# A change to a kernel

A Trainium2 kernel in raw Bass. Each change is traced through the code before it is run; then its result is given, and at the end why.

## The inputs

From the reference program:

~~~python
kernel_name = 'mk_xattn_ffn_d2_seqx_r4_53aaa3'
~~~

The reference program's inputs, by name, type and shape:

~~~text
x: float32 [4, 512, 256]
ctx_1024: float32 [4, 64, 256]
mask_1x1xSxS2_ik1: int32 [1, 1, 512, 64]
L0_xattn_tab_g: float32 [256]
L0_xattn_tab_b: float32 [256]
L0_xattn_vid_g: float32 [256]
L0_xattn_vid_b: float32 [256]
L0_xattn_Wq: float32 [256, 768]
L0_xattn_Wk: float32 [256, 768]
L0_xattn_Wv: float32 [256, 768]
L0_xattn_q_g: float32 [768]
L0_xattn_q_b: float32 [768]
L0_xattn_k_g: float32 [768]
L0_xattn_k_b: float32 [768]
L0_xattn_Wo: float32 [768, 256]
L0_xattn_bo: float32 [256]
L0_ffn_w1_w: float32 [1024, 256]
L0_ffn_w1_s: float32 [1024]
L0_ffn_w2_w: float32 [1024, 256]
L0_ffn_w2_s: float32 [1024]
L0_ffn_h1_w: float32 [1024, 1024]
L0_ffn_h1_s: float32 [1024]
L0_ffn_h2_w: float32 [1024, 1024]
L0_ffn_h2_s: float32 [1024]
L0_ffn_w3_w: float32 [256, 1024]
L0_ffn_w3_s: float32 [256]
L1_xattn_Wq: float32 [256, 256]
L1_xattn_bq: float32 [256]
L1_xattn_Wk: float32 [256, 256]
L1_xattn_bk: float32 [256]
L1_xattn_Wv: float32 [256, 256]
L1_xattn_bv: float32 [256]
L1_xattn_Wo: float32 [256, 256]
L1_xattn_bo: float32 [256]
L1_ffn_gate_w: float32 [256, 8]
L1_ffn_gate_b: float32 [8]
L1_ffn_w1: float32 [8, 256, 1024]
L1_ffn_b1: float32 [8, 1024]
L1_ffn_w2: float32 [8, 1024, 256]
L1_ffn_b2: float32 [8, 256]
~~~

## The kernel

This version passes the check below. Parts that the changes do not touch are left out, as marked.

~~~python
from contextlib import ExitStack
import numpy as np
import concourse.bass as bass
from concourse import mybir
F32 = mybir.dt.float32
F32R = mybir.dt.float32r
BF16 = mybir.dt.bfloat16
I32 = mybir.dt.int32
U32 = mybir.dt.uint32
ALU = mybir.AluOpType
ACT = mybir.ActivationFunctionType
AX = mybir.AxisListType
P = 128
B, S, D = 4, 512, 256
KEYS = 64
ROWS = B * KEYS
TT = S // P
NT = B * TT
# ... lines 19 to 29 left out
HID = 1024
KH = HID // P
# ... lines 32 to 58 left out
class Order:
    def __init__(self, eng, sem, turn=None, per_turn=0):
        self.eng, self.sem, self.turn, self.per_turn, self.n = eng, sem, turn, per_turn, 0
    def mark(self, ins):
        ins.then_inc(self.sem, 1)
        self.n += 1
    def join(self):
        if self.turn is None:
            self.eng.wait_ge(self.sem, self.n)
        else:
            after(self.eng, self.sem, self.turn, self.per_turn, self.n)
    def step(self, ins):
        self.mark(ins)
        self.join()
    def end(self):
        assert self.n == self.per_turn, (self.n, self.per_turn)
def build(nc, x, ctxt, mask, cols_d, rows_d, const_d, wk0_d, wv0_d, wq0_d, wo0_d, wk1_d, wv1_d, wq1_d, wo1_d,
          fw1_d, fw2_d, fh1_d, fh2_d, fw3_d, gate_w_d, ew1_d, ew2_d, eb2_d, rows_d2, ffn_copy, out):
    top = ExitStack()
    with top:
# ... lines 79 to 83 left out
        x_res = at("x_res", [P, NT, D], 0)
        const = at("const", [P, NCONST], 16)
        cols = at("cols", [P, NCOLS], 20)
        stats = at("stats", [P, NT + 4, 12], 20.3125)
        mean_var = at("mean_var", [P, NT + 4, 2], 21.25)
# ... lines 89 to 109 left out
        fw1 = at("fw1", [P, KD, HID], 37.5)
        fw2 = at("fw2", [P, KD, HID], 45.5)
        fh1 = at("fh1", [P, KH, HID], 53.5)
        fw3 = at("fw3", [P, KH, D], 85.5)
        fh2 = at("fh2", [P, KH, HID], 93.5)
# ... lines 115 to 141 left out
        f_ha = [at("f_ha_" + n, [P, KH, S], kb, F32R) for n, kb in (("hi", 125.5), ("lo", 141.5))]
# ... lines 143 to 200 left out
        ps = top.enter_context(nc.psum_tensor("ps", [P, 8, 512], F32))
        def con(name, n):
            return const[:, CONST_AT[name]:CONST_AT[name] + n]
        def col(name, i=0):
            return cols[:, COLS[name] + i:COLS[name] + i + 1]
        def row(name, n=D):
            return rows[:, ROW_AT[name]:ROW_AT[name] + n]
        ident = con("ident", P)
        x_tiles = x.rearrange("b (j p) d -> p (b j) d", p=P)
        out_rows = out.rearrange("b s d -> (b s) d")
        ld_small, ld_wq, ld_wk, ld_wv, ld_wo, ld_kv, ld_attn, ld_ffn, ld_h2 = (sem(n) for n in (
            "ld_small", "ld_wq", "ld_wk", "ld_wv", "ld_wo", "ld_kv", "ld_attn", "ld_ffn", "ld_h2"))
        ld_x = [sem(f"ld_x{b}") for b in range(B)]
        ffn_copied = sem("ffn_copied")
        loop_sems = []
        def loop_sem(name):
            loop_sems.append(sem(name))
            return loop_sems[-1]
        f_in = loop_sem("f_in")
        shift_own, shift_ready = sem("shift_own"), sem("shift_ready")
        f_tp_full, f_x_hi, f_x_lo, f_mm_full, f_act_out, f_up_taken, f_split, f_y_taken, f_var, f_norm, f_dve = (
            loop_sem("f_" + n) for n in ("tp_full", "x_hi", "x_lo", "mm_full", "act_out", "up_taken", "split",
                                         "y_taken", "var", "norm", "dve"))
        f_bits_sum, f_bits_or, f_checked = (sem("f_" + n) for n in ("bits_sum", "bits_or", "checked"))
        f_check_own = [sem(f"f_check_own{c}") for c in range(2)]
        e_tp_full, e_xT, e_up_full, e_h, e_down_full, e_sum, e_y_out = (
            sem("e_" + n) for n in ("tp_full", "xT", "up_full", "h", "down_full", "sum", "y_out"))
        ld_ew, rows_stored = sem("ld_ew"), sem("rows_stored")
        e_stored, e_gathered, e_w1, e_b2 = (
            [sem(f"e_{n}{u}") for u in range(TURN)] for n in ("stored", "gathered", "w1", "b2"))
        def moments(order, i, chunks):
            nc.vector.nop(nofuse=True)
            for c, chunk in enumerate(chunks):
                order.mark(nc.vector.bn_stats(stats[:, i, 6 * c:6 * c + 6], chunk))
# ... lines 235 to 240 stand in the diff
            return nc.gpsimd.tensor_tensor(rstd[:, i:i + n], var_eps[:, i:i + n], con("minus_half", n), ALU.pow)
        def center_scale(dst, src, i):
            return nc.vector.tensor_scalar(dst, src, mean_var[:, i, 0:1], rstd[:, i:i + 1], ALU.subtract, ALU.mult)
        def bit_steps(order, c, weights):
            bits = any_bits[c]
            pieces = []
            for w in weights:
                flat = w[:].bitcast(I32).rearrange("p k n -> p (k n)")
                pieces += [flat[:, n:n + BITS] for n in range(0, flat.shape[1], BITS)]
            so_far = pieces[0]
            for piece in pieces[1:]:
                order.step(nc.vector.tensor_tensor(bits[:], so_far, piece, ALU.bitwise_or))
                so_far = bits[:]
                yield
            n = BITS
            while n > P:
                n //= 2
                order.step(nc.vector.tensor_tensor(bits[:, 0:n], bits[:, 0:n], bits[:, n:2 * n], ALU.bitwise_or))
                yield
            order.step(nc.vector.tensor_scalar(bits[:, 0:n], bits[:, 0:n], 0xFFF, None, ALU.bitwise_and))
            nc.vector.tensor_reduce(weight_bits_f[:, c:c + 1], bits[:, 0:n], AX.X, ALU.max).then_inc(f_bits_or, 1)
            yield
        def all_partitions_bits(pe, c, bank):
            pe.wait_ge(f_bits_or, c + 1)
            nc.tensor.matmul(ps[:, bank, 0:1], con("ones", P), weight_bits_f[:, c:c + 1], start=True, stop=True)\
                .then_inc(f_bits_sum, 1)
        def take_bits(dve, c, bank):
            dve.wait_ge(f_bits_sum, c + 1)
            nc.vector.tensor_copy(inexact[:, c:c + 1], ps[:, bank, 0:1]).then_inc(f_checked, 1)
        def normalise(pool, dst, batch, done, done_turn, per_turn, first, src=x_res):
            def wide(ap):
                return ap.unsqueeze(2).broadcast_to([P, TT, D])
            pool.nop(nofuse=True)
            pool.tensor_tensor(dst, src[:, bass.ts(batch, TT), :], wide(mean_all[:, bass.ts(batch, TT)]),
                               ALU.subtract).then_inc(done, 1)
            after(pool, done, done_turn, per_turn, first + 1)
# ... lines 277 to 284 left out
        a_xvar, a_shift, a_z, a_x_full, a_x_out, a_y_full, a_prod, a_v_full, a_q_var, a_q_rstd, a_s_full, \
            a_s_taken, a_sub, a_exp, a_inv, a_prob, a_pT_full, a_pT_out, a_o_full, a_o_taken, a_bo, a_var, \
# ... lines 287 to 290 left out
        LAST = B - 1
# ... lines 292 to 297 left out
        def batch(b):
            return slice(b * TT, (b + 1) * TT)
        def head_half(h):
            return slice(h * DH0, (h + 1) * DH0)
        def attn0_sync(sp):
# ... lines 303 to 306 left out
            sp.dma_start(x_res[:, batch(0), :], x_tiles[:, batch(0), :]).then_inc(ld_x[0], 16)
            sp.dma_start(wv0[:], wv0_d).then_inc(ld_wv, 16)
            sp.dma_start(wo0[:], wo0_d).then_inc(ld_wo, 16)
            sp.dma_start(x_res[:, batch(1), :], x_tiles[:, batch(1), :]).then_inc(ld_x[1], 16)
# ... lines 311 to 314 left out
            for b in range(2, B):
                sp.dma_start(x_res[:, batch(b), :], x_tiles[:, batch(b), :]).then_inc(ld_x[b], 16)
# ... lines 317 to 322 left out
            for dst, src in zip((fw1, fw2, fh1, fw3), ffn_copy):
                sp.dma_start(dst[:], src).then_inc(ld_ffn, 16)
        def attn0_gpsimd(pool):
            def shift(b):
# ... lines 327 to 329 left out
                pool.tensor_tensor(shift_out[:, batch(b)], mean_var[:, batch(b), 0], rstd[:, batch(b)], ALU.mult)\
# ... lines 331 to 339 left out
            def add_bias(b):
                if b == 0:
                    pool.wait_ge(ld_kv, 64)
                pool.wait_ge(a_z, TT * (b + 1))
                tiles = x_res[:, batch(b), :]
                pool.tensor_tensor(tiles, tiles, row("bo0").unsqueeze(1).broadcast_to([P, TT, D]), ALU.add)\
                    .then_inc(a_bo, 1)
# ... lines 347 to 351 left out
            def keep(b):
                pool.wait_ge(a_var, TT * (b + 1))
                pool.tensor_tensor(rstd_all[:, batch(b)], var_eps[:, batch(b)], con("minus_half", TT), ALU.pow)\
                    .then_inc(a_norm, 1)
                pool.tensor_copy(mean_all[:, batch(b)], mean_var[:, batch(b), 0]).then_inc(a_norm, 1)
            for s in loop_sems:
                pool.sem_inc(s, 1)
            pool.sem_inc(f_y_taken, TT - 1)
            pool.wait_ge(ld_small, 48)
            pool.wait_ge(p_var, 1)
            rstd_pow(NT, 2).then_inc(p_rstd, 1)
            pool.wait_ge(p_cols, 1)
            pool.tensor_copy(qb_wide[:], scaled[:, PAIRS:2 * PAIRS].unsqueeze(2).broadcast_to([P, PAIRS, P]))\
                .then_inc(p_qb, 1)
            pool.wait_ge(p_mean, 1)
            for h in range(2):
                half = slice(h * PAIRS // 2, (h + 1) * PAIRS // 2)
                pool.tensor_tensor(wq0[:, half, :], wq0[:, half, :],
                                   w_mean[:].unsqueeze(1).broadcast_to([P, PAIRS // 2, D]), ALU.subtract)\
                    .then_inc(p_center, 1)
            shift(0)
            for r in range(2):
                pool.wait_ge(p_var, 2 + r)
                rstd_pow(NT + 2 + r).then_inc(p_rstd, 1)
            query_rstd(0)
            for b in range(B):
                if b < LAST:
                    shift(b + 1)
                else:
                    pool.wait_ge(a_norm, 2)
                    pool.wait_ge(a_x_full, KD * B)
                    normalise(pool, x_in[:], 0, f_in, 0, 2, 0)
                for j in range(TT):
                    divide(b, j)
                if b < LAST:
                    query_rstd(b + 1)
                if b:
                    keep(b - 1)
                add_bias(b)
            keep(LAST)
        def attn0_tensor(pe):
            def columns(b):
                pe.wait_ge(a_z, TT * (b + 1))
                if b >= 2:
                    pe.wait_ge(a_pT_out, PAIRS * (b - 1))
                for k in range(KD):
                    for j in range(TT):
                        ins = nc.tensor.transpose(ps[:, k, j * P:(j + 1) * P], x_in[:, j, k * P:(k + 1) * P], ident)
                    ins.then_inc(a_x_full, 1)
            def squares(b):
                pe.wait_ge(a_x_out, KD * (b + 1))
                for c in range(KD):
                    for k in range(KD):
                        ins = nc.tensor.matmul(ps[:, c, :], gram[:, k, c * P:(c + 1) * P], a_xT[:, k, :],
                                               start=(k == 0), stop=(k == KD - 1))
                    ins.then_inc(a_y_full, 1)
            def variances(b):
                pe.wait_ge(a_prod, KD * (b + 1))
                for j in range(TT):
                    for k in range(KD):
                        ins = nc.tensor.matmul(ps[:, 0, j:j + 1], a_sq[:, k, j * P:(j + 1) * P], con("ones", 1),
                                               start=(k == 0), stop=(k == KD - 1))
                ins.then_inc(a_v_full, 1)
            def half_scores(b, j, h):
                for k in range(KD):
                    ins = nc.tensor.matmul(ps[:, 2 + 2 * (j % 2) + h, 0:HALF], a_xT[:, k, j * P:(j + 1) * P],
                                           m_all[:, b, k, h * HALF:(h + 1) * HALF],
                                           start=(k == 0), stop=(k == KD - 1))
                return ins
            def scores(b, j):
                n = b * TT + j
                if n >= 2:
                    pe.wait_ge(a_s_taken, n - 1)
                half_scores(b, j, 0)
                half_scores(b, j, 1).then_inc(a_s_full, 1)
            def probabilities(b, first):
                if first == 0:
# ... lines 429 to 431 left out
                for g in range(first, first + 2):
# ... lines 433 to 449 left out
            def output(b, j):
# ... lines 451 to 453 left out
                elif j == 0:
# ... lines 455 to 458 left out
                if n >= 2:
                    pe.wait_ge(a_o_taken, n - 1)
# ... lines 461 to 636 left out
        def attn0_scalar(act):
            def rows_in(b):
# ... lines 639 to 641 left out
                for j in range(TT):
                    t = b * TT + j
                    nc.scalar.activation(x_in[:, j, :], x_res[:, t, :], ACT.Identity, scale=rstd[:, t:t + 1],
# ... lines 645 to 655 left out
            def probabilities(b, first):
                for g in range(first, first + 2):
# ... lines 658 to 733 left out
            for j in range(TT):
                act.wait_ge(a_pT_full, PAIRS * LAST + j + 1)
                act.wait_ge(a_o_full, TT * (LAST - 1) + j + 1)
                tokens = slice(j * P, (j + 1) * P)
                nc.scalar.activation(a_pT[:, 0:TT, tokens], ps[:, 2 * (j % 2), :].rearrange("p (g n) -> p g n", n=P),
                                     ACT.Identity)
                nc.scalar.activation(a_pT[:, TT:PAIRS, tokens],
                                     ps[:, 2 * (j % 2) + 1, 0:(PAIRS - TT) * P].rearrange("p (g n) -> p g n", n=P),
                                     ACT.Identity).then_inc(a_pT_out, 1)
        def attn0_vector(dve):
            order = Order(dve, p_dve)
            def x_stats(b):
                dve.wait_ge(ld_x[b], 16)
                for t in range(b * TT, (b + 1) * TT):
                    order.mark(nc.vector.bn_stats(stats[:, t, 0:6], x_res[:, t, :]))
                order.join()
                for t in range(b * TT, (b + 1) * TT):
                    order.mark(nc.vector.bn_aggr(mean_var[:, t, :], stats[:, t, 0:6]))
                order.join()
                nc.vector.tensor_scalar(var_eps[:, batch(b)], mean_var[:, batch(b), 1], 1.0 + EPS, EPS * EPS,
# ... lines 754 to 761 left out
                dve.wait_ge(a_v_full, b + 1)
                if b:
                    dve.wait_ge(a_q_rstd, b)
                nc.vector.tensor_scalar(q_var[:], ps[:, 0, 0:TT], 1.0 / INNER, EPS, ALU.mult, ALU.add)\
                    .then_inc(a_q_var, 1)
            def subtract_max(b, j):
                n = b * TT + j
                dve.wait_ge(a_s_full, n + 1)
                dve.wait_ge(a_q_rstd, b + 1)
                if b >= 2 and j == 0:
                    dve.wait_ge(a_pT_full, PAIRS * (b - 1))
                tok = a_tok[:, b % 2, j, :]
                nc.vector.scalar_tensor_tensor(
                    tok.rearrange("p (h n) -> p h n", h=2), ps[:, 2 + 2 * (j % 2):4 + 2 * (j % 2), 0:HALF],
                    q_rstd[:, j:j + 1], c_all[:, b, :].rearrange("p (h n) -> p h n", h=2), ALU.mult, ALU.add)\
                    .then_inc(a_s_taken, 1)
                dve.wait_ge(a_s_taken, n + 1)
                heads = tok.rearrange("p (n k) -> p n k", k=KEYS)
                top_ = head_max[:, j, 0:H0]
                order.step(nc.vector.tensor_reduce(top_, heads, AX.X, ALU.max))
                nc.vector.tensor_tensor(heads, heads, top_.unsqueeze(2).broadcast_to([P, H0, KEYS]), ALU.subtract)\
                    .then_inc(a_sub, 1)
            def invert_sum(b, j):
                dve.wait_ge(a_exp, TT * b + j + 1)
                if b:
                    dve.wait_ge(a_prob, TT * (b - 1) + j + 1)
                sums = head_sum[:, j, 0:H0]
                order.step(nc.vector.tensor_reduce(
                    sums, a_tok[:, b % 2, j, :].rearrange("p (n k) -> p n k", k=KEYS), AX.X, ALU.add))
                nc.vector.reciprocal(sums, sums).then_inc(a_inv, 1)
            def residual(b, j):
                n = b * TT + j
                dve.wait_ge(a_o_full, n + 1)
                if j == 0:
# ... lines 796 to 804 stand in the diff
            add_eps(NT, 2).then_inc(p_var, 1)
            nc.vector.tensor_scalar_mul(scaled[:, 0:2 * PAIRS], cols[:, COLS["q_g"]:COLS["q_g"] + 2 * PAIRS],
                                        DH0 ** -0.5).then_inc(p_cols, 1)
            nc.vector.tensor_scalar_mul(scaled[:, 2 * PAIRS:], cols[:, COLS["bq"]:COLS["bq"] + KD], DH1 ** -0.5)
            dve.wait_ge(p_cols, 1)
            for i, name in enumerate(("k_g", "k_b")):
                nc.vector.tensor_tensor(kq_cols[:, i * PAIRS:(i + 1) * PAIRS], cols[:, COLS[name]:COLS[name] + PAIRS],
                                        scaled[:, 0:PAIRS], ALU.mult).then_inc(p_cols, 1)
            dve.wait_ge(p_rstd, 1)
            for i in range(2):
                center_scale(ctx_norm[:, i, :], c_raw[:, i, :], NT + i).then_inc(p_norm, 1)
            dve.wait_ge(p_gram, 1)
            nc.vector.tensor_scalar(w_mean[:], ps[:, 3, 0:D], 1.0 / INNER, None, ALU.mult).then_inc(p_mean, 1)
            x_stats(0)
            for r in range(2):
                dve.wait_ge(p_k_full, r + 1)
                moments(order, NT + 2 + r, [ps[:, 4 + 2 * r + h, 0:HALF] for h in range(2)])
                add_eps(NT + 2 + r).then_inc(p_var, 1)
            for r in range(2):
                dve.wait_ge(p_rstd, 2 + r)
                center_scale(k_norm[:, r, :].rearrange("p (h n) -> p h n", h=2),
                             ps[:, 4 + 2 * r:6 + 2 * r, 0:HALF], NT + 2 + r).then_inc(p_norm, 1)
            for g in range(PAIRS):
                dve.wait_ge(p_kn_full, g // 2 + 1)
                dve.wait_ge(p_kq, 2 * (g // 2 + 1))
                nc.vector.tensor_scalar(kT[:, g, :], ps[:, 4 + g // 2, g % 2 * ROWS:(g % 2 + 1) * ROWS],
                                        col("k_g", g), col("k_b", g), ALU.mult, ALU.add).then_inc(p_kT, 1)
            products(0)
            for g in range(PAIRS):
                dve.wait_ge(p_m_full, g + 1)
                nc.vector.tensor_copy(m_all[:, :, :, (2 * g + 1) * KEYS:(2 * g + 2) * KEYS],
                                      ps[:, M_BANKS[g % 2][1], :].rearrange("p (c b k) -> p b c k", c=KD, b=B))\
                    .then_inc(p_odd, 1)
            for i in range(PAIRS // 2):
                dve.wait_ge(p_c_full, i + 1)
                dst = c_all[:].rearrange("p b (g h k) -> p g b h k", g=PAIRS, h=2)
                nc.vector.tensor_copy(dst[:, 2 * i:2 * i + 2, :, 1, :],
                                      ps[:, 6, :].rearrange("p (g b k) -> p g b k", g=2, b=B)).then_inc(p_odd, 1)
            query_var(0)
            dve.wait_ge(p_even, PAIRS + PAIRS // 2)
            dve.wait_ge(p_odd, PAIRS + PAIRS // 2)
            subtract_max(0, 0)
            x_stats(1)
            subtract_max(0, 1)
            invert_sum(0, 0)
            dve.wait_ge(ld_kv, 64)
            order.step(nc.vector.tensor_copy(keep_f[:], mask_i[:].unsqueeze(2).broadcast_to([P, TT, 2, KEYS])))
            nc.vector.tensor_scalar(keep_f[:], keep_f[:], 0.0, None, ALU.not_equal).then_inc(p_mask, 1)
            for r in range(2):
                half = slice(r * KEYS, (r + 1) * KEYS)
                nc.vector.tensor_copy(each_key[half], ident[half, half].unsqueeze(1).broadcast_to([KEYS, G1, KEYS]))\
                    .then_inc(p_mask, 1)
            subtract_max(0, 2)
            invert_sum(0, 1)
            subtract_max(0, 3)
            invert_sum(0, 2)
            invert_sum(0, 3)
            dve.wait_ge(ld_kv, 64)
            for b in range(B):
                dve.wait_ge(p_unit, ACT_UNITS + 1 + b // 2)
                bank = UNIT_BANKS[(ACT_UNITS + b // 2) % len(UNIT_BANKS)]
                nc.vector.tensor_tensor(v1[:, b, :], ps[:, bank, b % 2 * D:(b % 2 + 1) * D], row("bv"), ALU.add)\
                    .then_inc(p_v1, 1)
            dve.wait_ge(p_last, 1)
            nc.vector.tensor_scalar(fillT[:], ps[:, UNIT_BANKS[(ACT_UNITS + 2) % len(UNIT_BANKS)], :], -1.0, MASKED,
# ... lines 870 to 876 stand in the diff
                subtract_max(b, 1)
                invert_sum(b, 0)
                subtract_max(b, 2)
                invert_sum(b, 1)
                residual(b - 1, 0)
                subtract_max(b, 3)
                residual(b - 1, 1)
                invert_sum(b, 2)
                residual(b - 1, 2)
                invert_sum(b, 3)
                products(b + 1)
                if b >= 2:
# ... lines 889 to 894 stand in the diff
            subtract_max(LAST, 0)
            subtract_max(LAST, 1)
            invert_sum(LAST, 0)
            subtract_max(LAST, 2)
            invert_sum(LAST, 1)
            subtract_max(LAST, 3)
            invert_sum(LAST, 2)
            residual(LAST - 1, 0)
            residual(LAST - 1, 1)
            invert_sum(LAST, 3)
            ffn_split(dve, 0, 4)
            residual(LAST - 1, 2)
            next(steps, None)
# ... lines 908 to 919 stand in the diff
                                    ALU.pow).then_inc(norm, 1)
            pool.tensor_copy(mean_all[:, bass.ts(turn, TT)], mean_var[:, 0:TT, 0]).then_inc(norm, 1)
        def ring_bank(n):
            return 2 + n % RING
        def ring_free(pe, turn, n):
            n -= RING
            if n < 0:
                if n >= -TT:
                    after(pe, f_y_taken, turn, TT, n + TT)
            elif n < 2 * KH:
                after(pe, *((f_up_taken, turn, KH) if n % 2 else (f_act_out, turn, F_HID)), n // 2 + 1)
            else:
                after(pe, f_act_out, turn, F_HID, KH + n - 2 * KH + 1)
        F_MM = 4 * KH + TT
        RANK_AT, RANK_BANK = 2 * TT * E, (4, 5, 1, 5)
        LATE = 2
        g_act, g_own, g_end, hot_ready, expert_ready, token_ready, bf_ready, rank_full, lo_ready, hi_ready, \
            place_token, place_tile, place_full, weight_hot, weight_full, weight_ready, g_sub = (sem(n) for n in (
                "g_act", "g_own", "g_end", "hot_ready", "expert_ready", "token_ready", "bf_ready", "rank_full",
                "lo_ready", "hi_ready", "place_token", "place_tile", "place_full", "weight_hot", "weight_full",
                "weight_ready", "g_sub"))
        c_z, c_x_full, c_x_out, c_q_full, c_q_out, c_s_full, c_sub, c_exp, c_inv, c_prob, c_pT_full, c_pT_even, c_pT_odd, \
            c_pv_full, c_pv_out, c_wo_full, c_wo_taken, c_keys, c_values, c_bo, c_var, c_norm, c_shift, c_xn, c_s_own, \
            c_r_own, g_tp, g_out, g_mm, g_logits, c_xn_last = (sem(n) for n in (
                "c_z", "c_x_full", "c_x_out", "c_q_full", "c_q_out", "c_s_full", "c_sub", "c_exp", "c_inv", "c_prob",
                "c_pT_full", "c_pT_even", "c_pT_odd", "c_pv_full", "c_pv_out", "c_wo_full", "c_wo_taken", "c_keys",
                "c_values", "c_bo", "c_var", "c_norm", "c_shift", "c_xn", "c_s_own", "c_r_own", "g_tp", "g_out", "g_mm",
                "g_logits", "c_xn_last"))
        PAIR_EVEN = PAIRS1 // 2
        def first_or(buffers, b):
            return buffers[0] if b == 0 else buffers[1 + b % (len(buffers) - 1)]
        def ffn_columns(pe, b, bank):
            after(pe, f_in, b, 2, 2)
# ... lines 953 to 964 left out
        def ffn_sync(sp):
            sp.wait_ge(a_o_full, NT)
            sp.wait_ge(f_bits_or, 1)
            sp.dma_start(fh2[:], ffn_copy[4]).then_inc(ld_h2, 16)
        def ffn_gpsimd(pool):
            for i in range(B):
# ... lines 971 to 977 left out
                tiles = slice(i * TT, (i + 1) * TT)
# ... lines 979 to 984 left out
        def ffn_tensor(pe):
            def product(exact, out, w, x, w_at, x_at, signal, swap=False):
                n = w.shape[1]
                def passes(one_pass):
                    for k in range(n):
                        ins = step(one_pass, out, w, x, w_at, x_at, k, swap)
                    ins.then_inc(signal, 1)
                with pe.If(exact == 0):
                    passes(True)
                with pe.Else():
                    passes(False)
# ... lines 996 to 1004 left out
            def two_products(exact, outs, w, x, w_ats, x_ats, signal, ready, swap=False):
                def passes(one_pass):
                    for k in range(KH - LATE):
                        ready(k)
                        step(one_pass, outs[0], w, x, w_ats[0], x_ats[0], k, swap)
                    for k in range(KH - LATE):
                        step(one_pass, outs[1], w, x, w_ats[1], x_ats[1], k, swap)
                    for k in range(KH - LATE, KH):
                        ready(k)
                        ins = step(one_pass, outs[0], w, x, w_ats[0], x_ats[0], k, swap)
                    ins.then_inc(signal, 1)
                    for k in range(KH - LATE, KH):
                        ins = step(one_pass, outs[1], w, x, w_ats[1], x_ats[1], k, swap)
                    ins.then_inc(signal, 1)
                with pe.If(exact == 0):
                    passes(True)
                with pe.Else():
                    passes(False)
            pe.wait_ge(f_checked, 1)
            first, second = pe.value_load(inexact[0:1, 0:1]), None
            for i in range(B):
                after(pe, f_x_lo, i, KD, KD)
                for o in range(KH):
                    for n, w in ((2 * o, fw1), (2 * o + 1, fw2)):
                        ring_free(pe, i, n)
                        if i == 0 and n == 4:
                            pe.wait_ge(a_o_taken, NT)
                        product(first, ps[:, ring_bank(n), :], w, f_xT, slice(o * P, (o + 1) * P),
                                slice(0, S), f_mm_full)
                for at_, w, src in ((2 * KH, fh1, f_ha), (3 * KH, fh2, f_hb)):
                    if w is fh2 and i == 0:
                        all_partitions_bits(pe, 1, 0)
                        pe.wait_ge(f_checked, 2)
                        second = pe.value_load(inexact[0:1, 1:2])
                    flag = first if w is fh1 else second
                    parts = [slice(o * P, (o + 1) * P) for o in range(KH)]
                    ring_free(pe, i, at_)
                    ring_free(pe, i, at_ + 1)
                    two_products(flag, [ps[:, ring_bank(at_ + o), :] for o in range(2)], w, src, parts[0:2],
                                 [slice(0, S)] * 2, f_mm_full,
                                 lambda k: after(pe, f_split, i, F_HID, at_ - 2 * KH + k + 1))
                    for o in range(2, KH):
                        ring_free(pe, i, at_ + o)
                        product(flag, ps[:, ring_bank(at_ + o), :], w, src, parts[o], slice(0, S), f_mm_full)
                        if w is fh2 and i == LAST and o == 3:
                            after(pe, f_in, B, 2, 2)
                            attn1_columns(pe, 0)
                        if w is fh2 and i == LAST and o == 5:
                            attn1_queries(pe, 0)
                if i + 1 < B:
                    ffn_columns(pe, i + 1, 0)
# ... lines 1056 to 1067 stand in the diff
                for m in range(F_HID):
                    o = m % KH
                    n = 2 * o if m < KH else m + KH
                    after(act, f_mm_full, i, F_MM, n + 1)
                    after(act, f_split, i, F_HID, max(m - 2, 0))
                    nc.scalar.activation(f_raw[:, m % 3, :], ps[:, ring_bank(n), :],
                                         ACT.Silu if m < KH else ACT.Gelu,
                                         scale=col(("w1_s", "h1_s", "h2_s")[m // KH], o)).then_inc(f_act_out, 1)
                    if i == LAST and m == 2 * KH + 3:
                        attn1_columns_out(act, 0)
                    if i == LAST and m == 2 * KH + 5:
                        attn1_queries_out(act, 0)
        def ffn_vector(dve):
            for i in range(B):
                order = Order(dve, f_dve, i, F_HID + 3 * TT)
                for m in range(F_HID):
                    o = m % KH
                    raw = f_raw[:, m % 3, :]
                    if m < KH:
                        after(dve, f_mm_full, i, F_MM, 2 * o + 2)
                        after(dve, f_act_out, i, F_HID, m + 1)
                        nc.vector.scalar_tensor_tensor(raw, ps[:, ring_bank(2 * o + 1), :], col("w2_s", o), raw,
                                                       ALU.mult, ALU.mult).then_inc(f_up_taken, 1)
                        after(dve, f_up_taken, i, KH, o + 1)
                    else:
                        after(dve, f_act_out, i, F_HID, m + 1)
                    hi, lo = (part[:, o, :] for part in (f_hb if m // KH == 1 else f_ha))
                    order.step(nc.vector.tensor_copy(hi, raw))
# ... lines 1096 to 1102 stand in the diff
                if i + 1 < B:
                    ffn_split(dve, i + 1, 0)
                for j in range(TT):
                    after(dve, f_mm_full, i, F_MM, 4 * KH + j + 1)
                    x_tile = x_res[:, i * TT + j, :]
                    nc.vector.tensor_tensor(f_tmp[:, j % 2, :], ps[:, ring_bank(4 * KH + j), 0:D], row("s3"), ALU.mult)\
                        .then_inc(f_y_taken, 1)
                    after(dve, f_y_taken, i, TT, TT - 1 + j + 1)
                    if j == 0:
                        after(dve, f_norm, i, 2, 0)
                    order.step(nc.vector.tensor_tensor(x_tile, x_tile, f_tmp[:, j % 2, :], ALU.add))
                    moments(order, j, [x_tile])
                    add_eps(j).then_inc(f_var, 1)
                order.end()
        def attn1_columns(pe, b):
            if b:
                pe.wait_ge(c_z, TT * b)
            if b >= 3:
                pe.wait_ge(c_pv_out, NG1 * (b - 2))
            for k in range(KD):
                for j in range(TT):
                    ins = nc.tensor.transpose(ps[:, k, j * P:(j + 1) * P], x_in[:, j, k * P:(k + 1) * P], ident)
                ins.then_inc(c_x_full, 1)
        def attn1_queries(pe, b):
            pe.wait_ge(c_x_out, KD * (b + 1))
            for o in range(NG1):
                for k in range(KD):
                    ins = nc.tensor.matmul(ps[:, o, :], wq1[:, k, o * P:(o + 1) * P], first_or(c_xT, b)[:, k, :],
                                           start=(k == 0), stop=(k == KD - 1))
                ins.then_inc(c_q_full, 1)
        def attn1_columns_out(act, b):
            for k in range(KD):
                act.wait_ge(c_x_full, KD * b + k + 1)
# ... lines 1136 to 1141 left out
        def attn1_sync(sp):
# ... lines 1143 to 1145 left out
            for b in range(B):
                tiles = slice(b * TT, (b + 1) * TT)
                sp.wait_ge(c_wo_taken, TT * (b + 1))
                sp.dma_start(rows_at[:, tiles, D:2 * D], x_res[:, tiles, :]).then_inc(rows_stored, 16)
# ... lines 1150 to 1164 left out
        def attn1_gpsimd(pool):
# ... lines 1166 to 1175 left out
            def add_bias(b):
                if b:
                    pool.wait_ge(c_z, TT * b)
                tiles = x_res[:, b * TT:(b + 1) * TT, :]
                pool.tensor_tensor(tiles, tiles, row("bo1").unsqueeze(1).broadcast_to([P, TT, D]), ALU.add)\
                    .then_inc(c_bo, 1)
# ... lines 1182 to 1186 left out
            def rows_scale(b):
                tiles = slice(b * TT, (b + 1) * TT)
                pool.wait_ge(c_var, TT * (b + 1))
                rstd_pow(b * TT, TT).then_inc(c_norm, 1)
                pool.wait_ge(c_norm, b + 1)
                pool.tensor_tensor(shift_out[:, tiles], mean_var[:, tiles, 0], rstd[:, tiles], ALU.mult)\
# ... lines 1193 to 1195 left out
            for b in range(B):
                if 1 <= b < LAST:
                    attn1_keys(pool, b + 1)
                add_bias(b)
                values(b)
                if b == 0:
                    for dst, name in ((g_before, "before"), (g_ones, "ones")):
                        pool.tensor_copy(dst[:], con(name, P)).then_inc(bf_ready, 1)
                    for first in (g_first_i, *g_first):
                        pool.memset(first[:, 0:E], 0.0).then_inc(bf_ready, 1)
# ... lines 1206 to 1210 left out
            for j in range(TT):
                pool.wait_ge(c_var, TT * LAST + j + 1)
                rstd_pow(TT * LAST + j).then_inc(c_norm, 1)
        def attn1_tensor(pe):
            def scores(b, j):
# ... lines 1216 to 1225 left out
                halves = [(ps[:, 2 + 2 * (j % 2) + r, :], slice(r * KEYS, (r + 1) * KEYS)) for r in range(2)]
# ... lines 1227 to 1235 left out
            def probabilities(b, first, n):
                if first == 0:
# ... lines 1238 to 1240 left out
                for m in range(first, first + n):
# ... lines 1242 to 1258 left out
            def project(b, j):
# ... lines 1260 to 1262 left out
                if n >= 2:
                    pe.wait_ge(c_wo_taken, n - 1)
# ... lines 1265 to 1382 left out
        def attn1_scalar(act):
# ... lines 1384 to 1386 left out
            def rows_in(b):
                act.wait_ge(shift_ready, b + 1)
                act.wait_ge(c_x_full, KD * b)
                for j in range(TT):
                    t = b * TT + j
                    nc.scalar.activation(x_in[:, j, :], x_res[:, t, :], ACT.Identity, scale=rstd_all[:, t:t + 1],
                                         bias=shift_in[:, t:t + 1]).then_inc(c_z, 1)
            def rows_out(b, first=0, n=TT):
                act.wait_ge(c_shift, 2 * (b + 1))
                for t in range(b * TT + first, b * TT + first + n):
                    nc.scalar.activation(xn_e[:, t, :], x_res[:, t, :], ACT.Identity, scale=rstd[:, t:t + 1],
                                         bias=shift_out[:, t:t + 1]).then_inc(c_xn, 1)
            def probabilities(b, first, n):
                for m in range(first, first + n):
# ... lines 1401 to 1454 left out
        def choose(order, b):
            tiles = slice(b * TT, (b + 1) * TT)
# ... lines 1457 to 1464 left out
        def token_rank(order, b):
            tiles = slice(b * TT, (b + 1) * TT)
            ranks = ps[:, RANK_BANK[b], RANK_AT:RANK_AT + TT * E].rearrange("p (t e) -> p t e", e=E)
            order.eng.wait_ge(hot_ready, b + 1)
            order.step(nc.vector.tensor_tensor(g_slot[:, tiles, :], ranks, g_hot[:, tiles, :], ALU.mult))
            order.step(nc.vector.tensor_reduce(g_slotf[:, tiles], g_slot[:, tiles, :], AX.X, ALU.add))
            order.step(nc.vector.tensor_copy(g_slot_i[:, tiles], g_slotf[:, tiles]))
            order.mark(nc.vector.tensor_scalar(g_hi[:, tiles], g_slot_i[:, tiles], 7, None, ALU.logical_shift_right))
            order.step(nc.vector.tensor_scalar(g_lo[:, tiles], g_slot_i[:, tiles], P - 1, None, ALU.bitwise_and))
        def spread_ranks(b):
            tiles = slice(b * TT, (b + 1) * TT)
            nc.vector.tensor_tensor(g_lo_hot[:, tiles, :], g_lo[:, tiles].unsqueeze(2).broadcast_to([P, TT, P]),
                                    con("count", P).unsqueeze(1).broadcast_to([P, TT, P]), ALU.is_equal)\
                .then_inc(lo_ready, 1)
        def attn1_vector(dve):
            s_order = Order(dve, c_s_own)
            r_order = Order(dve, c_r_own)
            def subtract_max(b, j):
                dve.wait_ge(c_s_full, TT * b + j + 1)
                if b >= 2:
                    dve.wait_ge(c_pT_full, PAIRS1 * (b - 1))
                logits = ps[:, 2 + 2 * (j % 2):4 + 2 * (j % 2), :].rearrange("p o (g k) -> p (o g) k", k=KEYS)
                top_ = head_max[:, j, :]
                s_order.step(nc.vector.tensor_reduce(top_, logits, AX.X, ALU.max))
                nc.vector.tensor_tensor(c_tok[b % 2][:, j], logits, top_.unsqueeze(2).broadcast_to([P, H1, KEYS]),
                                        ALU.subtract).then_inc(c_sub, 1)
            def invert_sum(b, j):
                dve.wait_ge(c_exp, TT * b + j + 1)
                if b:
                    dve.wait_ge(c_prob, TT * (b - 1) + j + 1)
                sums = head_sum[:, j, :]
                s_order.step(nc.vector.tensor_reduce(sums, c_tok[b % 2][:, j], AX.X, ALU.add))
                nc.vector.reciprocal(sums, sums).then_inc(c_inv, 1)
            def residual(b, j):
                n = b * TT + j
                dve.wait_ge(c_wo_full, n + 1)
                if j == 0:
# ... lines 1502 to 1510 stand in the diff
                center_scale(xn_e[:, t, :], x_res[:, t, :], t).then_inc(c_xn_last, 1)
            def gate_logits(b):
                bank = 4 + b % 2 if b < LAST else 0
                dve.wait_ge(g_mm, b + 1 if b < LAST else LAST + TT)
                nc.vector.tensor_tensor(
                    g_e[:, b * TT:(b + 1) * TT, :], ps[:, bank, 0:TT * E].rearrange("p (t e) -> p t e", e=E),
                    row("gate_b", E).unsqueeze(1).broadcast_to([P, TT, E]), ALU.add).then_inc(g_logits, 1)
            g_order = Order(dve, g_own)
            def rank(b):
                dve.wait_ge(rank_full, b + 1)
                token_rank(g_order, b)
                spread_ranks(b)
            def last_probabilities(m):
                dve.wait_ge(c_pT_full, PAIRS1 * LAST + m + 1)
                dve.wait_ge(c_pv_full, NG1 * LAST)
                nc.vector.tensor_copy(c_pT[:, m, :], ps[:, m % 2, :]).then_inc(c_pT_odd, 1)
            for b in range(B):
                subtract_max(b, 0)
                subtract_max(b, 1)
                if b >= 2:
                    residual(b - 2, 0)
                invert_sum(b, 0)
                subtract_max(b, 2)
                if b >= 2:
                    residual(b - 2, 1)
                invert_sum(b, 1)
                subtract_max(b, 3)
                invert_sum(b, 2)
                if 2 <= b < LAST:
                    residual(b - 2, 2)
                invert_sum(b, 3)
                if b == LAST:
                    residual(b - 2, 2)
                if b >= 2:
                    residual(b - 2, 3)
            residual(B - 2, 0)
            residual(B - 2, 1)
            residual(B - 2, 2)
            last_probabilities(1)
            residual(B - 2, 3)
# ... lines 1551 to 1558 left out
            residual(LAST, 0)
            residual(LAST, 1)
            last_rows_out(0)
            residual(LAST, 2)
            last_rows_out(1)
            residual(LAST, 3)
# ... lines 1565 to 1691 left out
        def moe_vector(dve):
            order = Order(dve, g_end)
# ... lines 1694 to 1771 left out
        with nc.Block() as block:
            @block.sync
            def _(sp):
# ... lines 1775 to 1779 left out
            def _(pool):
# ... lines 1781 to 1785 left out
            def _(pe):
# ... lines 1787 to 1791 left out
            def _(act):
# ... lines 1793 to 1797 left out
            def _(dve):
# ... lines 1799 to 1822 left out
def kernel(**inputs):
# ... lines 1824 to 1854 left out
    ffn_copy = [nc.dram_tensor(k + "_copy", arrays["in_" + k].shape, F32, kind="Internal").ap()
                for k in ("fw1", "fw2", "fh1", "fw3", "fh2")]
    build(nc, *args, *scratch, ffn_copy, out)
    return run_bass_kernel_spmd(nc, [arrays], core_ids=[0]).results[0]["out_0"]
~~~

## The check

Each version is built for the chip and then run in the instruction-level simulator with its race detector on. The run must end, and the outputs must be finite and agree with the reference within bounds. A version can fail by a data race, a semaphore race, a deadlock, NaN or inf, wrong values, a read of memory that it has not written, or a refusal by the build. The simulator fills memory that was never written with NaN and refuses most reads of bytes that still belong to an earlier tile.

## Change 1, to the kernel above

~~~diff
--- before.py
+++ after.py
@@ -235,6 +235,13 @@
             order.join()
             nc.vector.nop(nofuse=True)
             order.step(nc.vector.bn_aggr(mean_var[:, i, :], stats[:, i, 0:6 * len(chunks)]))
+        def tile_moments(order, b):
+            for t in range(b * TT, (b + 1) * TT):
+                order.mark(nc.vector.bn_stats(stats[:, t, 0:6], x_res[:, t, :]))
+            order.join()
+            for t in range(b * TT, (b + 1) * TT):
+                order.mark(nc.vector.bn_aggr(mean_var[:, t, :], stats[:, t, 0:6]))
+            order.join()
         def add_eps(i, n=1):
             return nc.vector.tensor_scalar_add(var_eps[:, i:i + n], mean_var[:, i:i + n, 1], EPS)
         def rstd_pow(i, n=1):
@@ -796,9 +803,10 @@
                     dve.wait_ge(a_bo, b + 1)
                 x_tile = x_res[:, n, :]
                 nc.vector.tensor_tensor(x_tile, x_tile, ps[:, 7 - j % 2, 0:D], ALU.add).then_inc(a_o_taken, 1)
-                dve.wait_ge(a_o_taken, n + 1)
-                moments(order, n, [x_tile])
-                add_eps(n).then_inc(a_var, 1)
+            def new_stats(b):
+                dve.wait_ge(a_o_taken, TT * (b + 1))
+                tile_moments(order, b)
+                add_eps(b * TT, TT).then_inc(a_var, TT)
             dve.wait_ge(ld_small, 48)
             for i in range(2):
                 moments(order, NT + i, [c_raw[:, i, :]])
@@ -870,7 +878,7 @@
                                     ALU.add, ALU.mult).then_inc(p_mask, 1)
             products(1)
             query_var(1)
-            steps = bit_steps(Order(dve, f_check_own[0]), 0, (fh1, fw1, fw2, fw3))
+            steps = bit_steps(Order(dve, f_check_own[0]), 0, (fh1, fw1, fw2))
             for b in range(1, LAST):
                 subtract_max(b, 0)
                 x_stats(b + 1)
@@ -889,6 +897,7 @@
                     next(steps, None)
                 residual(b - 1, 3)
                 query_var(b + 1)
+                new_stats(b - 1)
                 if b == 1:
                     dve.wait_ge(ld_ffn, 64)
                 next(steps, None)
@@ -908,12 +917,16 @@
             residual(LAST - 1, 3)
             next(steps, None)
             residual(LAST, 0)
+            for _ in range(2):
+                next(steps, None)
+            residual(LAST, 1)
             for _ in steps:
                 pass
-            for j in range(1, TT):
-                residual(LAST, j)
-                if j == TT - 2:
-                    take_bits(dve, 0, 0)
+            take_bits(dve, 0, 0)
+            residual(LAST, 2)
+            residual(LAST, 3)
+            new_stats(LAST - 1)
+            new_stats(LAST)
         def keep_moments(pool, turn, norm):
             pool.nop(nofuse=True)
             nc.gpsimd.tensor_tensor(rstd_all[:, bass.ts(turn, TT)], var_eps[:, 0:TT], con("minus_half", TT),
@@ -1056,12 +1069,12 @@
                 tokens = [slice(j * P, (j + 1) * P) for j in range(TT)]
                 ring_free(pe, i, 4 * KH)
                 ring_free(pe, i, 4 * KH + 1)
-                two_products(first, [ps[:, ring_bank(4 * KH + j), 0:D] for j in range(2)], fw3, f_ha,
+                two_products(second, [ps[:, ring_bank(4 * KH + j), 0:D] for j in range(2)], fw3, f_ha,
                              [slice(0, D)] * 2, tokens[0:2], f_mm_full,
                              lambda k: after(pe, f_split, i, F_HID, 2 * KH + k + 1), swap=True)
                 for j in range(2, TT):
                     ring_free(pe, i, 4 * KH + j)
-                    product(first, ps[:, ring_bank(4 * KH + j), 0:D], fw3, f_ha, slice(0, D), tokens[j],
+                    product(second, ps[:, ring_bank(4 * KH + j), 0:D], fw3, f_ha, slice(0, D), tokens[j],
                             f_mm_full, swap=True)
         def ffn_scalar(act):
             for i in range(B):
@@ -1096,7 +1109,7 @@
                     nc.vector.tensor_tensor(lo, raw, hi.bitcast(F32), ALU.subtract).then_inc(f_split, 1)
                     if m == KH - 1 and i == 0:
                         dve.wait_ge(ld_h2, 16)
-                        for _ in bit_steps(Order(dve, f_check_own[1]), 1, (fh2,)):
+                        for _ in bit_steps(Order(dve, f_check_own[1]), 1, (fh2, fw3)):
                             pass
                     if m == 2 * KH - 1 and i == 0:
                         take_bits(dve, 1, 0)
@@ -1502,9 +1515,14 @@
                     dve.wait_ge(c_bo, b + 1)
                 x_tile = x_res[:, n, :]
                 nc.vector.tensor_tensor(x_tile, x_tile, ps[:, 7 - j % 2, 0:D], ALU.add).then_inc(c_wo_taken, 1)
-                dve.wait_ge(c_wo_taken, n + 1)
-                moments(r_order, n, [x_tile])
-                add_eps(n).then_inc(c_var, 1)
+                if b == LAST:
+                    dve.wait_ge(c_wo_taken, n + 1)
+                    moments(r_order, n, [x_tile])
+                    add_eps(n).then_inc(c_var, 1)
+                elif j == TT - 1:
+                    dve.wait_ge(c_wo_taken, n + 1)
+                    tile_moments(r_order, b)
+                    add_eps(b * TT, TT).then_inc(c_var, TT)
             def last_rows_out(j):
                 t = TT * LAST + j
                 dve.wait_ge(c_norm, B - 1 + j + 1)
~~~

### Trace

1. The diff, hunk by hunk.
   - Hunk 1 adds `tile_moments(order, b)`: four `bn_stats` into `stats[:, t, 0:6]`, a join, four `bn_aggr` into `mean_var[:, t, :]`, a join.
   - Hunk 2 takes the per-tile wait, `moments` and `add_eps(n)` out of the attn0 `residual`. It adds `new_stats(b)`, which waits `a_o_taken` at `TT*(b+1)` and adds TT to `a_var`.
   - Hunk 3 drops `fw3` from bit check 0.
   - Hunk 4 calls `new_stats(b - 1)` after `query_var(b + 1)` in the loop over 1..LAST-1.
   - Hunk 5 reorders the tail: `residual(LAST, 0)`, two bit steps, `residual(LAST, 1)`, the remaining steps, `take_bits(dve, 0, 0)`, `residual(LAST, 2)`, `residual(LAST, 3)`, `new_stats(LAST - 1)`, `new_stats(LAST)`.
   - Hunk 6 makes the `fw3` products use `second`.
   - Hunk 7 makes bit check 1 cover `(fh2, fw3)`.
   - Hunk 8 batches the attn1 statistics for b < LAST, with `c_var` raised by TT; batch LAST stays per tile.

2. Hunk 1: is each same-engine read ordered? The Trainium skill's VectorE page says the DRAIN does not make a same-engine read-after-write safe, so a semaphore is needed. `order.mark` increments on each `bn_stats`, and `order.join()` waits for the full count `self.n` before the first `bn_aggr`. A second join precedes `add_eps`. The input tile `x_res[:, t, :]` is written by the residual add, and `new_stats` waits `a_o_taken >= TT * (b + 1)`: 4 for b=0, 8 for b=1, 16 for b=3. Each tile's add raises it by one, so the wait covers all four tiles. The chain is complete. The slots 0..15 of `stats` and `mean_var` are the ones the passing code used for the same tiles, and `NT + 4` rows contain them.

3. The batched `add_eps(b * TT, TT)` writes `var_eps[:, 4b:4b+4]`, and its completion raises `a_var` by 4. The pool reads `var_eps[:, batch(b)]` in `keep(b)` after `a_var >= TT * (b + 1)`. The thresholds 4, 8, 12, 16 match the jumps. The data side is sound wherever the waits can be met.

4. Can they be met? The pool's order within trip b of `attn0_gpsimd` is: `shift(b + 1)` (or the `normalise` for b = LAST), four `divide(b, j)`, `query_rstd(b + 1)` if b < LAST, then `if b: keep(b - 1)`, then `add_bias(b)`. `keep(b - 1)` begins with `pool.wait_ge(a_var, TT * b)`. `add_bias(b)` raises `a_bo` to b + 1. On the Vector side `residual(b, 0)` waits `dve.wait_ge(a_bo, b + 1)` under `if j == 0:`.

5. First trips. Pool b=0: no `keep`, `add_bias(0)` makes `a_bo` 1. DVE b=1: `residual(0, 0)` waits `a_bo >= 1`, met. After `residual(0, 3)` and `query_var(2)` comes `new_stats(0)`, giving `a_var` = 4. Pool b=1: `query_rstd(2)` can be served because `query_var(2)` precedes `new_stats(0)`; then `keep(0)` needs 4, met; `add_bias(1)` makes `a_bo` 2.

6. Middle trip. DVE b=2: `residual(1, j)` needs `a_bo >= 2`, met. `query_var(3)`, then `new_stats(1)`, `a_var` = 8. Pool b=2: `keep(1)` needs 8, met; `add_bias(2)` makes `a_bo` 3. The DVE loop `range(1, LAST)` is 1, 2, so it ends here with `a_var` at 8.

7. Last trip. The DVE tail runs `residual(LAST - 1, 0..3)`, needing `a_bo >= 3`, met. These no longer touch `a_var`. Then comes `residual(LAST, 0)`, needing `a_bo >= 4`. The pool at b=3 executes `keep(2)`, which is `pool.wait_ge(a_var, 12)`, and only afterwards `add_bias(3)`, the fourth increment of `a_bo`. The increment that takes `a_var` from 8 to 12 is in `new_stats(LAST - 1)`, placed after `residual(LAST, 3)`, hence behind `residual(LAST, 0)` in the Vector queue.

8. Does another writer break the ring? `a_var` was raised in `residual` by the removed `add_eps(n).then_inc(a_var, 1)`; the printed replacement is in `new_stats` alone. The initial `pool.sem_inc` covers `loop_sems`, made by `loop_sem`, and the extra one is for `f_y_taken`; `a_var` and `a_bo` come from the separate `a_` names and `a_bo` is raised in `add_bias`. In the old code `residual(2, 0..3)` raised `a_var` to 12 before `residual(3, 0)`, so the pool could go on. Now the Vector queue waits for `a_bo` = 4 while the pool waits for `a_var` = 12. The cycle closes on every schedule.

9. Hunks 3, 6 and 7: `fw3` now belongs to flag 1. `second` is loaded in trip i=0 before the `fh2` product, and the `fw3` product follows it in the same trip, so it is not None. `fw3` was loaded before `ld_ffn >= 64`, waited earlier on the same Vector queue. The `flat` slices of the weights that `bit_steps` reads have already landed. Nothing fails here.

10. Hunk 5's `take_bits` waits `f_bits_sum >= 1`; the printed lines omit where PE issues check 0's sum, so its place is left open. It lies behind the stalled wait in any case.

11. Hunk 8: batches 0..2 raise `c_var` to 4, 8, 12; the last gives 13..16. The pool waits `TT * (b + 1)` and then `TT * LAST + j + 1`, which match. `residual(b, 3)` waits `c_wo_taken >= 4b + 4` before reading the batch. The position of each `rows_scale` call is partly left out, but this phase is never reached.

12. Weighing: data ordering of the batched statistics holds, and the flags agree. The certain fault is the ring of step 7, `keep(2)` waiting for `a_var` 12 ahead of `add_bias(3)`, and `residual(3, 0)` waiting for `a_bo` 4 ahead of `new_stats(2)`. The forecast is a hang in the last batch of the first attention block.

Verdict before the run: it deadlocks (chance of passing: 2 in 100).

### Result

The version deadlocked.

~~~text
DeadlockException: Deadlock detected!
simulate(): machine quiescent with 41 timeline(s) still parked — deadlock:
  core 0 I-1803: parked on SemWait { wait: SyncWait { sync_type: semaphore, id: 203, ant_name: Some("a_o_taken"), wait_mode: sem_ge_imm, wait_value: Some(13), wait_reg: None }, receive_overhead_ns: 29 }
  core 0 I-214: parked on SemWait { wait: SyncWait { sync_type: semaphore, id: 202, ant_name: Some("a_o_full"), wait_mode: sem_ge_imm, wait_value: Some(16), wait_reg: None }, receive_overhead_ns: 0 }
  core 0 I-830: parked on SemWait { wait: SyncWait { sync_type: semaphore, id: 205, ant_name: Some("a_var"), wait_mode: sem_ge_imm, wait_value: Some(12), wait_reg: None }, receive_overhead_ns: 35 }
[cut]
~~~

## Trying a fix

Step 7 found it. In the cut message, `a_var` 12 is `keep(2)`; `a_o_taken` 13 is `output` at n = 14, starved because `residual(LAST, 0)` never runs; `a_o_full` 16 is `ffn_sync` downstream. The repair must put `new_stats(LAST - 1)` ahead of `residual(LAST, 0)`.

~~~diff
--- before.py
+++ after.py
@@ -916,4 +916,5 @@
             next(steps, None)
             residual(LAST - 1, 3)
+            new_stats(LAST - 1)
             next(steps, None)
             residual(LAST, 0)
@@ -926,5 +927,4 @@
             residual(LAST, 2)
             residual(LAST, 3)
-            new_stats(LAST - 1)
             new_stats(LAST)
         def keep_moments(pool, turn, norm):
~~~

After `residual(LAST - 1, 3)`, `a_o_taken` is 12, so `new_stats(LAST - 1)` can run and raise `a_var` to 12; `keep(2)` and `add_bias(3)` follow, and `a_bo` reaches 4. `new_stats(LAST)` stays last, since `keep(LAST)` follows `add_bias(LAST)`. No count changes. The main remaining risk is the earlier `take_bits(dve, 0, 0)`, whose matching PE line is left out, and then the attn1 batching, which has not yet run. Chance of passing: 84 in 100.

The patched version passed the check.

The run confirms that the deadlock is gone and that the earlier `take_bits(dve, 0, 0)` and the attn1 batching pass in the simulator; the patched version was not run on a chip. The patch cures the fault and keeps the batching. It gives up only the late place of `new_stats(LAST - 1)`, whose statistics now precede `residual(LAST, 0)`. A place after the following `next(steps, None)` would also break the cycle. The statement above that the repair must move `new_stats(LAST - 1)` is too strict: putting `add_bias(b)` ahead of `keep(b - 1)` in the Pool queue would break this cycle as well.

## Why change 1 failed

The deciding rule comes from the code: each of two in-order queues waits for an increment that stands behind the other's wait, so neither can reach it. Before the change, `residual` raised `a_var` tile by tile, so batch 2 was counted before `residual(LAST, 0)`. A chip would hang too (not run): the Trainium skill's page on debugging hangs names unsatisfiable semaphore waits as a cause.

The trace in hindsight. The forecast of a hang was right, by the real cause, and step 7 decided it.

Step 10 rested on left-out PE lines for check 0's sum, and step 11 partly on the unseen `rows_scale` calls. The deadlock itself reaches neither place. The patched version keeps both and passes, which settles those doubts for the simulator. Steps 2, 3 and 9 found no fault, and the patched version also keeps the batched statistics and the moved `fw3` check.

To carry over. When a change moves a semaphore increment later in one engine's queue, walk the queue of each engine that waits on it to each wait it feeds, and check whether an increment placed behind that wait is needed, directly or through further queues, before the moved one, in the last trip as well as the first.
